# Replace the dense eight-expert feed-forward with top-2 routing through per-expert token lists in DRAM and accumulating scatters into the output

A Trainium2 kernel in Tile, reviewed for correctness before it was run.

## The reference

~~~python
import numpy as np
import jax
import jax.numpy as jnp
def _softmax(x, axis=-1):
    return jax.nn.softmax(x, axis=axis)
def _gelu(x):
    return jax.nn.gelu(x, approximate=True)
def _silu(x):
    return jax.nn.silu(x)
def _sigmoid(x):
    return jax.nn.sigmoid(x)
def _layernorm(x, axis=-1, eps=1e-05):
    m = jnp.mean(x, axis=axis, keepdims=True)
    v = jnp.var(x, axis=axis, keepdims=True)
    return (x - m) / jnp.sqrt(v + eps)
def _scatter_add(tgt, idx, src, axis=0):
    return tgt.at[idx].add(src)
def _segment_sum(src, seg, n):
    return jax.ops.segment_sum(src, seg, n)
kernel_name = 'mk_perceiver_d1_seqx_r2_348fa1'
def setup_inputs(seed: int=0):
    np.random.seed(seed)
    _w = jnp.asarray
    def _rec_inputs():
        import jax
        import jax.numpy as jnp
        _rk = jax.random.key(seed)
        x = -0.0003929 + 0.9999 * jax.random.normal(jax.random.fold_in(_rk, 1), (32, 32, 512), jnp.float32)
        _lenS = 32 - jax.random.randint(jax.random.fold_in(_rk, 7), (32,), 0, max(1, 32 // 4) + 1, jnp.int32)
        _lenS2 = 257 - jax.random.randint(jax.random.fold_in(_rk, 8), (32,), 0, max(1, 257 // 4) + 1, jnp.int32)
        _ctx_768P = jax.random.normal(jax.random.fold_in(_rk, 11), (32, 16, 384), jnp.float32)
        _ctx_768c = jax.random.dirichlet(jax.random.fold_in(_rk, 511), 0.3 * jnp.ones((16,), jnp.float32), (32, 257))
        _ctx_768t = jnp.einsum('bsk,bkd->bsd', _ctx_768c, _ctx_768P)
        _ctx_768t = _ctx_768t * jax.lax.rsqrt(jnp.mean(jnp.square(_ctx_768t)) + 1e-12) * 0.953939
        ctx_768 = -7.36909e-05 + 0.999899 * (_ctx_768t + 0.3 * jax.random.normal(jax.random.fold_in(_rk, 611), (32, 257, 384), jnp.float32))
        return (x, ctx_768)
    x, ctx_768 = _rec_inputs()
    def _L0_xattn_setup():
        import jax, jax.numpy as jnp
        import numpy as np
        EPS = 1e-05
        def layernorm(x, g, b):
            mu = jnp.mean(x, axis=-1, keepdims=True)
            var = jnp.mean(jnp.square(x - mu), axis=-1, keepdims=True)
            return (x - mu) * jax.lax.rsqrt(var + EPS) * g + b
        key = jax.random.key(seed)
        ks = jax.random.split(key, 12)
        B, L1, L2 = (8, 1024, 1024)
        D1, D2, E = (512, 384, 512)
        s1, s2, se = (D1 ** (-0.5), D2 ** (-0.5), E ** (-0.5))
        return {'modality1': jax.random.normal(ks[0], (B, L1, D1), jnp.float32), 'modality2': jax.random.normal(ks[1], (B, L2, D2), jnp.float32), 'ln1_g': jnp.ones((D1,), jnp.float32), 'ln1_b': jnp.zeros((D1,), jnp.float32), 'ln2_g': jnp.ones((D2,), jnp.float32), 'ln2_b': jnp.zeros((D2,), jnp.float32), 'Wq': jax.random.normal(ks[2], (D1, E), jnp.float32) * s1, 'bq': jax.random.normal(ks[3], (E,), jnp.float32) * 0.01, 'Wk': jax.random.normal(ks[4], (D2, E), jnp.float32) * s2, 'bk': jax.random.normal(ks[5], (E,), jnp.float32) * 0.01, 'Wv': jax.random.normal(ks[6], (D2, E), jnp.float32) * s2, 'bv': jax.random.normal(ks[7], (E,), jnp.float32) * 0.01, 'Wo': jax.random.normal(ks[8], (E, D1), jnp.float32) * se, 'bo': jax.random.normal(ks[9], (D1,), jnp.float32) * 0.01}
    _L0_xattn_all = _L0_xattn_setup()
    _L0_xattn_in = {k: v for k, v in _L0_xattn_all.items() if k in ('ln1_g', 'ln1_b', 'ln2_g', 'ln2_b', 'Wq', 'bq', 'Wk', 'bk', 'Wv', 'bv', 'Wo', 'bo')}
    del _L0_xattn_all
    def _L0_attn_setup():
        import jax, jax.numpy as jnp
        import numpy as np
        EMBED_DIM = 512
        NUM_HEADS = 16
        HEAD_DIM = EMBED_DIM // NUM_HEADS
        def apply_rope(x):
            B, T, H, D = x.shape
            half = D // 2
            theta = 10000.0 ** (-jnp.arange(half, dtype=x.dtype) / half)
            freqs = jnp.arange(T, dtype=x.dtype)[:, None] * theta[None, :]
            cos = freqs.reshape(1, T, 1, half)
            sin = jnp.sin(freqs).reshape(1, T, 1, half)
            cos = jnp.cos(freqs).reshape(1, T, 1, half)
            x1, x2 = (x[..., :half], x[..., half:])
            return jnp.concatenate([x1 * cos - x2 * sin, x1 * sin + x2 * cos], axis=-1)
        key = jax.random.key(seed)
        ks = jax.random.split(key, 9)
        s = 1.0 / np.sqrt(EMBED_DIM)
        inp = {'x': jax.random.normal(ks[0], (4, 1024, EMBED_DIM), dtype=jnp.float32), 'Wq': jax.random.uniform(ks[1], (EMBED_DIM, EMBED_DIM), jnp.float32, -s, s), 'bq': jnp.zeros((EMBED_DIM,), jnp.float32), 'Wk': jax.random.uniform(ks[2], (EMBED_DIM, EMBED_DIM), jnp.float32, -s, s), 'bk': jnp.zeros((EMBED_DIM,), jnp.float32), 'Wv': jax.random.uniform(ks[3], (EMBED_DIM, EMBED_DIM), jnp.float32, -s, s), 'bv': jnp.zeros((EMBED_DIM,), jnp.float32), 'Wo': jax.random.uniform(ks[4], (EMBED_DIM, EMBED_DIM), jnp.float32, -s, s), 'bo': jnp.zeros((EMBED_DIM,), jnp.float32)}
        return inp
    _L0_attn_all = _L0_attn_setup()
    _L0_attn_in = {k: v for k, v in _L0_attn_all.items() if k in ('Wq', 'bq', 'Wk', 'bk', 'Wv', 'bv', 'Wo', 'bo')}
    del _L0_attn_all
    def _L0_ffn_setup():
        import jax, jax.numpy as jnp
        import numpy as np
        DIM = 512
        NUM_EXPERTS = 8
        ACTIVE_EXPERTS = 2
        EXPERT_DIM = 1024
        key = jax.random.key(seed)
        k1, k2, k3, k4 = jax.random.split(key, 4)
        x = jax.random.normal(k1, (1, 1024, DIM), dtype=jnp.float32)
        gate_w = jax.random.normal(k2, (NUM_EXPERTS, DIM), dtype=jnp.float32) * 0.02
        balance_bias = jnp.zeros((NUM_EXPERTS,), dtype=jnp.float32)
        w1 = jax.random.normal(k3, (NUM_EXPERTS, EXPERT_DIM, DIM), dtype=jnp.float32) * 0.02
        w2 = jax.random.normal(k4, (NUM_EXPERTS, DIM, EXPERT_DIM), dtype=jnp.float32) * 0.02
        return {'x': x, 'gate_w': gate_w, 'balance_bias': balance_bias, 'w1': w1, 'w2': w2}
    _L0_ffn_all = _L0_ffn_setup()
    _L0_ffn_in = {k: v for k, v in _L0_ffn_all.items() if k in ('gate_w', 'balance_bias', 'w1', 'w2')}
    del _L0_ffn_all
    return {'x': x, 'ctx_768': ctx_768, 'L0_xattn_ln1_g': _L0_xattn_in['ln1_g'], 'L0_xattn_ln1_b': _L0_xattn_in['ln1_b'], 'L0_xattn_ln2_g': _L0_xattn_in['ln2_g'], 'L0_xattn_ln2_b': _L0_xattn_in['ln2_b'], 'L0_xattn_Wq': _L0_xattn_in['Wq'], 'L0_xattn_bq': _L0_xattn_in['bq'], 'L0_xattn_Wk': _L0_xattn_in['Wk'], 'L0_xattn_bk': _L0_xattn_in['bk'], 'L0_xattn_Wv': _L0_xattn_in['Wv'], 'L0_xattn_bv': _L0_xattn_in['bv'], 'L0_xattn_Wo': _L0_xattn_in['Wo'], 'L0_xattn_bo': _L0_xattn_in['bo'], 'L0_attn_Wq': _L0_attn_in['Wq'], 'L0_attn_bq': _L0_attn_in['bq'], 'L0_attn_Wk': _L0_attn_in['Wk'], 'L0_attn_bk': _L0_attn_in['bk'], 'L0_attn_Wv': _L0_attn_in['Wv'], 'L0_attn_bv': _L0_attn_in['bv'], 'L0_attn_Wo': _L0_attn_in['Wo'], 'L0_attn_bo': _L0_attn_in['bo'], 'L0_ffn_gate_w': _L0_ffn_in['gate_w'], 'L0_ffn_balance_bias': _L0_ffn_in['balance_bias'], 'L0_ffn_w1': _L0_ffn_in['w1'], 'L0_ffn_w2': _L0_ffn_in['w2']}
def reference(x, ctx_768, L0_xattn_ln1_g, L0_xattn_ln1_b, L0_xattn_ln2_g, L0_xattn_ln2_b, L0_xattn_Wq, L0_xattn_bq, L0_xattn_Wk, L0_xattn_bk, L0_xattn_Wv, L0_xattn_bv, L0_xattn_Wo, L0_xattn_bo, L0_attn_Wq, L0_attn_bq, L0_attn_Wk, L0_attn_bk, L0_attn_Wv, L0_attn_bv, L0_attn_Wo, L0_attn_bo, L0_ffn_gate_w, L0_ffn_balance_bias, L0_ffn_w1, L0_ffn_w2):
    import jax
    import jax.numpy as jnp
    def _L0_xattn_ref(modality1, modality2, ln1_g, ln1_b, ln2_g, ln2_b, Wq, bq, Wk, bk, Wv, bv, Wo, bo):
        import jax, jax.numpy as jnp
        import numpy as np
        EPS = 1e-05
        def layernorm(x, g, b):
            mu = jnp.mean(x, axis=-1, keepdims=True)
            var = jnp.mean(jnp.square(x - mu), axis=-1, keepdims=True)
            return (x - mu) * jax.lax.rsqrt(var + EPS) * g + b
        E = Wq.shape[1]
        scaling = E ** (-0.5)
        x1 = layernorm(modality1, ln1_g, ln1_b)
        x2 = layernorm(modality2, ln2_g, ln2_b)
        q = x1 @ Wq + bq
        k = x2 @ Wk + bk
        v = x2 @ Wv + bv
        scores = jnp.einsum('bqe,bke->bqk', q, k) * scaling
        attn = jax.nn.softmax(scores, axis=-1)
        ctx = jnp.einsum('bqk,bke->bqe', attn, v)
        return ctx @ Wo + bo
    def _L0_attn_ref(x, Wq, bq, Wk, bk, Wv, bv, Wo, bo):
        import jax, jax.numpy as jnp
        import numpy as np
        EMBED_DIM = 512
        NUM_HEADS = 16
        HEAD_DIM = EMBED_DIM // NUM_HEADS
        def apply_rope(x):
            B, T, H, D = x.shape
            half = D // 2
            theta = 10000.0 ** (-jnp.arange(half, dtype=x.dtype) / half)
            freqs = jnp.arange(T, dtype=x.dtype)[:, None] * theta[None, :]
            cos = freqs.reshape(1, T, 1, half)
            sin = jnp.sin(freqs).reshape(1, T, 1, half)
            cos = jnp.cos(freqs).reshape(1, T, 1, half)
            x1, x2 = (x[..., :half], x[..., half:])
            return jnp.concatenate([x1 * cos - x2 * sin, x1 * sin + x2 * cos], axis=-1)
        B, T, C = x.shape
        H, D = (NUM_HEADS, HEAD_DIM)
        q = (x @ Wq.T + bq).reshape(B, T, H, D)
        k = (x @ Wk.T + bk).reshape(B, T, H, D)
        v = (x @ Wv.T + bv).reshape(B, T, H, D)
        q = apply_rope(q)
        k = apply_rope(k)
        scores = jnp.einsum('bthd,bshd->bhts', q, k) / np.sqrt(D).astype(x.dtype)
        attn = jax.nn.softmax(scores, axis=-1)
        out = jnp.einsum('bhts,bshd->bthd', attn, v).reshape(B, T, C)
        return out @ Wo.T + bo
    def _L0_ffn_ref(x, gate_w, balance_bias, w1, w2):
        import jax, jax.numpy as jnp
        import numpy as np
        DIM = 512
        NUM_EXPERTS = 8
        ACTIVE_EXPERTS = 2
        EXPERT_DIM = 1024
        B, S, D = x.shape
        T = B * S
        xf = x.reshape(T, D)
        gate_logits = jnp.einsum('td,ed->te', xf, gate_w)
        gate_scores = jax.nn.sigmoid(gate_logits + balance_bias)
        topk_scores, topk_idx = jax.lax.top_k(gate_scores, ACTIVE_EXPERTS)
        topk_scores = topk_scores / (topk_scores.sum(axis=-1, keepdims=True) + 1e-06)
        comb = jnp.zeros((T, NUM_EXPERTS), dtype=x.dtype)
        comb = comb.at[jnp.arange(T)[:, None], topk_idx].add(topk_scores)
        h = jax.nn.silu(jnp.einsum('td,ehd->teh', xf, w1))
        expert_out = jnp.einsum('teh,edh->ted', h, w2)
        out = jnp.einsum('te,ted->td', comb, expert_out)
        return out.reshape(B, S, D)
    x = x + _L0_xattn_ref(_layernorm(x, axis=-1), ctx_768, L0_xattn_ln1_g, L0_xattn_ln1_b, L0_xattn_ln2_g, L0_xattn_ln2_b, L0_xattn_Wq, L0_xattn_bq, L0_xattn_Wk, L0_xattn_bk, L0_xattn_Wv, L0_xattn_bv, L0_xattn_Wo, L0_xattn_bo)
    x = x + _L0_attn_ref(_layernorm(x, axis=-1), L0_attn_Wq, L0_attn_bq, L0_attn_Wk, L0_attn_bk, L0_attn_Wv, L0_attn_bv, L0_attn_Wo, L0_attn_bo)
    x = x + _L0_ffn_ref(_layernorm(x, axis=-1), L0_ffn_gate_w, L0_ffn_balance_bias, L0_ffn_w1, L0_ffn_w2)
    return x
_drawn_inputs = setup_inputs
def setup_inputs(seed=0):
    import zlib
    import numpy as np
    out = dict(_drawn_inputs(seed))
    spreads = {'L0_xattn_ln1_g': (1.0, 0.2),
     'L0_xattn_ln1_b': (0.0, 0.376),
     'L0_xattn_ln2_g': (1.0, 0.2),
     'L0_xattn_ln2_b': (0.0, 0.1),
     'L0_attn_bq': (0.0, 0.8),
     'L0_attn_bk': (0.0, 0.8),
     'L0_attn_bv': (0.0, 0.1),
     'L0_attn_bo': (0.0, 0.1),
     'L0_ffn_balance_bias': (0.0, 0.1)}
    factors = {'L0_xattn_bq': 27.769,
     'L0_xattn_bk': 64.0,
     'L0_xattn_bv': 5.362,
     'L0_xattn_bo': 4.322,
     'L0_attn_Wq': 3.067,
     'L0_attn_Wk': 2.801}
    for name, (base, spread) in spreads.items():
        noise = np.random.default_rng([zlib.crc32(name.encode()), seed]).standard_normal(out[name].shape)
        drawn = base * np.exp(spread * noise) if base else spread * noise
        out[name] = jnp.asarray(drawn.astype(out[name].dtype))
    for name, factor in factors.items():
        out[name] = (out[name] * factor).astype(out[name].dtype)
    return out
~~~

## The kernel before

This version passed the check below.

~~~python
from contextlib import ExitStack
import concourse.bass as bass
import concourse.tile as tile
from concourse import mybir
from concourse.bass import ts
from concourse.masks import make_identity
from concourse._compat import with_exitstack
F32 = mybir.dt.float32
AF = mybir.ActivationFunctionType
ALU = mybir.AluOpType
AX = mybir.AxisListType
PSUM = bass.MemoryType.PSUM
P = 128
EPS = 1e-5
T = 32
S = 257
NK = 256
D = 512
DC = 384
KD = D // P
KC = DC // P
HD = 32
NH = D // HD
NTT = 8
NE = 8
FF = 1024
KF = FF // P
XSCALE = D ** -0.5
ASCALE = HD ** -0.5
G1, B1, G2, B2, BQ, BK, BV, NCOL = 0, 4, 8, 11, 14, 18, 22, 26
RBO, RAQ, RAK, RAV, RAO, RBB, NROW = 0, 512, 1024, 1536, 2048, 2560, 2568
CCOS, CSIN, CTRI, NCON = 0, 32, 64, 128
@with_exitstack
def tile_perceiver_layer(
    ctx: ExitStack,
    tc: tile.TileContext,
    x: bass.AP,
    ctx_768: bass.AP,
    cols: bass.AP,
    rows: bass.AP,
    consts: bass.AP,
    xWq: bass.AP,
    xWkT: bass.AP,
    xWv: bass.AP,
    xWo: bass.AP,
    aWqT: bass.AP,
    aWkT: bass.AP,
    aWvT: bass.AP,
    aWoT: bass.AP,
    gateT: bass.AP,
    w1T: bass.AP,
    w2T: bass.AP,
    out: bass.AP,
):
    nc = tc.nc
    cpool = ctx.enter_context(tc.tile_pool(name="const", bufs=1))
    xpool = ctx.enter_context(tc.tile_pool(name="xres", bufs=1))
    spool = ctx.enter_context(tc.tile_pool(name="small", bufs=4))
    ewp = ctx.enter_context(tc.tile_pool(name="experts", bufs=3))
    ps = ctx.enter_context(tc.tile_pool(name="ps", bufs=4, space=PSUM))
    x_sb = xpool.tile([P, NTT, D], F32, name="x_sb")
    for t in range(NTT):
        nc.sync.dma_start(x_sb[:, t, :], x[ts(t, P), :])
    col = cpool.tile([P, NCOL], F32, name="col")
    nc.sync.dma_start(col, cols)
    con = cpool.tile([P, NCON], F32, name="con")
    nc.sync.dma_start(con, consts)
    gw = cpool.tile([P, KD, NE], F32, name="gw")
    nc.sync.dma_start(gw, gateT.rearrange("(k p) e -> p k e", p=P))
    ident = cpool.tile([P, P], F32, name="ident")
    make_identity(nc, ident)
    mhalf = cpool.tile([P, 16], F32, name="mhalf")
    nc.gpsimd.memset(mhalf, -0.5)
    def evac_scale_bias(i, o, src, scale, bias):
        if i % 2 == 0:
            nc.scalar.activation(o, src, AF.Identity, bias=bias, scale=scale)
        else:
            nc.vector.tensor_scalar(o, src, scale, bias, ALU.mult, ALU.add)
    def evac(i, o, src):
        if i % 2 == 0:
            nc.scalar.copy(o, src)
        else:
            nc.vector.tensor_copy(o, src)
    def rstd_of(mv, n):
        ve = spool.tile([P, n], F32, tag="ve", name="ve")
        nc.vector.tensor_scalar_add(ve, mv[:, :, 1], EPS)
        rs = spool.tile([P, n], F32, tag="rs", name="rs")
        nc.gpsimd.tensor_tensor(rs, ve, mhalf[:, :n], ALU.pow)
        return rs
    def stats_of(src, mv):
        st = spool.tile([P, nc.vector.BN_STATS_DIM], F32, tag="st", name="st")
        nc.vector.bn_stats(st, src)
        nc.vector.bn_aggr(mv, st)
    def normalize(o, src):
        mv = spool.tile([P, 1, 2], F32, tag="mv1", name="mv")
        stats_of(src, mv[:, 0, :])
        rs = rstd_of(mv, 1)
        nc.vector.tensor_scalar(
            o, src, mv[:, 0, 0:1], rs, ALU.subtract, ALU.mult
        )
    def load_expert(dst, src):
        for k in range(2):
            n = src.shape[0] // 2
            nc.gpsimd.dma_start(
                dst.rearrange("p (h r) -> p h r", h=2)[:, k, :].rearrange(
                    "p (k f) -> p k f", f=src.shape[1]
                ),
                src[ts(k, n), :].rearrange("(k p) f -> p k f", p=P),
            )
    def expert_weights(e):
        w1 = ewp.tile([P, KD * FF], F32, tag="ew", name="w1")
        load_expert(w1, w1T[e])
        w2 = ewp.tile([P, KF * D], F32, tag="ew", name="w2")
        load_expert(w2, w2T[e])
        return (
            w1.rearrange("p (k f) -> p k f", f=FF),
            w2.rearrange("p (k f) -> p k f", f=D),
        )
    with ExitStack() as attn:
        wp = attn.enter_context(tc.tile_pool(name="weights", bufs=4))
        rp = attn.enter_context(tc.tile_pool(name="rows", bufs=1))
        def load_weight(src, name):
            k, n = src.shape[0] // P, src.shape[1]
            w = wp.tile([P, KD, D], F32, tag="w", name=name)
            wv = w.rearrange("p k d -> p (k d)")[:, : k * n].rearrange(
                "p (k n) -> p k n", n=n
            )
            nc.scalar.dma_start(wv, src.rearrange("(k p) n -> p k n", p=P))
            return wv
        wq = load_weight(xWq, "wq")
        wkT = load_weight(xWkT, "wkT")
        wv = load_weight(xWv, "wv")
        wo = load_weight(xWo, "wo")
        row = rp.tile([P, NROW], F32, name="row")
        nc.scalar.dma_start(row, rows.broadcast_to([P, NROW]))
        with ExitStack() as xa:
            fm = xa.enter_context(tc.tile_pool(name="fm", bufs=2))
            qp = xa.enter_context(tc.tile_pool(name="qp", bufs=1))
            cx = xa.enter_context(tc.tile_pool(name="cx", bufs=2))
            wk = xa.enter_context(tc.tile_pool(name="xwork", bufs=2))
            ps2 = xa.enter_context(tc.tile_pool(name="psx", bufs=4, space=PSUM))
            q2T = qp.tile([P, KC, NTT * P], F32, name="q2T")
            qb = qp.tile([P, NTT], F32, name="qb")
            def load_ctx(g):
                n = cx.tile([P, 4, 2, DC], F32, tag="n", name="n")
                for b in range(4):
                    nc.sync.dma_start(
                        n[:, b],
                        ctx_768[4 * g + b, 0:NK, :].rearrange(
                            "(p c) d -> p c d", c=2
                        ),
                    )
                nl = cx.tile([P, DC], F32, tag="nl", name="nl")
                for b in range(4):
                    nc.sync.dma_start(
                        nl[ts(b, T), :],
                        ctx_768[4 * g + b, NK : NK + 1, :].broadcast_to([T, DC]),
                    )
                return n, nl
            loaded = {0: load_ctx(0), 1: load_ctx(1)}
            for h in range(2):
                x1T = fm.tile([P, KD, 4 * P], F32, tag="fm", name="x1T")
                for i in range(4):
                    t = 4 * h + i
                    y = wk.tile([P, D], F32, tag="y", bufs=3, name="y")
                    normalize(y, x_sb[:, t, :])
                    y2 = wk.tile([P, D], F32, tag="y", bufs=3, name="y2")
                    normalize(y2, y)
                    pt = ps2.tile([P, KD, P], F32, tag="pt", name="pt")
                    for k in range(KD):
                        nc.tensor.transpose(pt[:, k, :], y2[:, ts(k, P)], ident)
                    for k in range(KD):
                        evac_scale_bias(
                            k,
                            x1T[:, k, ts(i, P)],
                            pt[:, k, :],
                            col[:, G1 + k : G1 + k + 1],
                            col[:, B1 + k : B1 + k + 1],
                        )
                qT = fm.tile([P, KD, 4 * P], F32, tag="fm", name="qT")
                for e in range(KD):
                    pq = ps.tile([P, D], F32, tag="ps", name="pq")
                    for k in range(KD):
                        nc.tensor.matmul(
                            pq, wq[:, k, ts(e, P)], x1T[:, k, :],
                            start=(k == 0), stop=(k == KD - 1),
                        )
                    nc.scalar.activation(
                        qT[:, e, :], pq, AF.Identity,
                        bias=col[:, BQ + e : BQ + e + 1],
                    )
                for c in range(KC):
                    pq = ps.tile([P, D], F32, tag="ps", name="pq2")
                    for e in range(KD):
                        nc.tensor.matmul(
                            pq, wkT[:, e, ts(c, P)], qT[:, e, :],
                            start=(e == 0), stop=(e == KD - 1),
                        )
                    evac(c, q2T[:, c, ts(h, 4 * P)], pq)
                pb = ps.tile([P, D], F32, tag="ps", name="pb")
                for i in range(4):
                    for e in range(KD):
                        nc.tensor.matmul(
                            pb[:, i : i + 1],
                            qT[:, e, ts(i, P)],
                            col[:, BK + e : BK + e + 1],
                            start=(e == 0), stop=(e == KD - 1),
                        )
                nc.vector.tensor_copy(qb[:, ts(h, 4)], pb[:, 0:4])
            aq = load_weight(aWqT, "aq")
            ak = load_weight(aWkT, "ak")
            experts = {0: expert_weights(0)}
            for h in range(2):
                cT = fm.tile([P, KD, 4 * P], F32, tag="fm", name="cT")
                for i in range(4):
                    g = 4 * h + i
                    n, nl = loaded.pop(g)
                    mv = spool.tile([P, 9, 2], F32, tag="mv9", name="mv9")
                    for r in range(8):
                        stats_of(n[:, r // 2, r % 2, :], mv[:, r, :])
                    stats_of(nl, mv[:, 8, :])
                    rs = rstd_of(mv, 9)
                    for r in range(9):
                        v = n[:, r // 2, r % 2, :] if r < 8 else nl
                        nc.vector.tensor_scalar(
                            v, v, mv[:, r, 0:1], rs[:, r : r + 1],
                            ALU.subtract, ALU.mult,
                        )
                    x2T = cx.tile([P, KC, 4, S], F32, tag="x2T", name="x2T")
                    for c in range(KC):
                        sc = col[:, G2 + c : G2 + c + 1]
                        bi = col[:, B2 + c : B2 + c + 1]
                        for bp in range(2):
                            pt = ps2.tile([P, 2, 2, P], F32, tag="pt", name="pt")
                            for j in range(4):
                                nc.tensor.transpose(
                                    pt[:, j // 2, j % 2, :],
                                    n[:, 2 * bp + j // 2, j % 2, ts(c, P)],
                                    ident,
                                )
                            evac_scale_bias(
                                c + bp,
                                x2T[:, c, 2 * bp : 2 * bp + 2, 0:NK],
                                pt.rearrange("p b c k -> p b (c k)"),
                                sc, bi,
                            )
                    pt = ps2.tile([P, 4, P], F32, tag="pt", name="ptl")
                    for c in range(KC):
                        nc.tensor.transpose(pt[:, c, :], nl[:, ts(c, P)], ident)
                    for c in range(KC):
                        nc.vector.tensor_scalar(
                            x2T[:, c, :, NK : NK + 1],
                            pt[:, c, :].rearrange("p (b q) -> p b q", q=T)[:, :, 0:1],
                            col[:, G2 + c : G2 + c + 1],
                            col[:, B2 + c : B2 + c + 1],
                            ALU.mult, ALU.add,
                        )
                    pscore = ps.tile([P, D], F32, tag="ps", name="pscore")
                    for c in range(KC):
                        for b in range(4):
                            nc.tensor.matmul(
                                pscore[ts(b, T), 0:S],
                                q2T[:, c, g * P + b * T : g * P + (b + 1) * T],
                                x2T[:, c, b, :],
                                start=(c == 0), stop=(c == KC - 1),
                            )
                    sc = wk.tile([P, S], F32, tag="sc", name="sc")
                    nc.vector.tensor_scalar_add(sc, pscore[:, 0:S], qb[:, g : g + 1])
                    mx = spool.tile([P, 1], F32, tag="mx", name="mx")
                    nc.vector.reduce_max(mx, sc, axis=AX.X)
                    nm = spool.tile([P, 1], F32, tag="nm", name="nm")
                    nc.vector.tensor_scalar_mul(nm, mx, -XSCALE)
                    ex = wk.tile([P, S], F32, tag="ex", name="ex")
                    sm = spool.tile([P, 1], F32, tag="sm", name="sm")
                    nc.scalar.activation(
                        ex, sc, AF.Exp, bias=nm, scale=XSCALE, accum_out=sm
                    )
                    rc = spool.tile([P, 1], F32, tag="rc", name="rc")
                    nc.vector.reciprocal(rc, sm)
                    el = spool.tile([P, 1], F32, tag="el", name="el")
                    nc.vector.tensor_mul(el, ex[:, NK : NK + 1], rc)
                    pt = ps2.tile([P, 4, P], F32, tag="pt", name="pte")
                    for c in range(2):
                        nc.tensor.transpose(pt[:, c, :], ex[:, ts(c, P)], ident)
                    eT = wk.tile([P, 2, P], F32, tag="eT", name="eT")
                    nc.scalar.copy(eT, pt[:, 0:2, :])
                    pc = ps.tile([P, D], F32, tag="ps", name="pc")
                    for c in range(2):
                        for b in range(4):
                            nc.tensor.matmul(
                                pc[ts(b, T), 0:DC],
                                eT[:, c, ts(b, T)],
                                n[:, b, c, :],
                                start=(c == 0), stop=(c == 1),
                            )
                    cm = wk.tile([P, DC], F32, tag="y", bufs=3, name="cm")
                    nc.scalar.activation(cm, pc[:, 0:DC], AF.Copy, scale=rc)
                    cr = wk.tile([P, DC], F32, tag="y", bufs=3, name="cr")
                    nc.vector.scalar_tensor_tensor(
                        cr, nl, el, cm, op0=ALU.mult, op1=ALU.add
                    )
                    if g + 2 < NTT:
                        loaded[g + 2] = load_ctx(g + 2)
                    pt = ps2.tile([P, 4, P], F32, tag="pt", name="ptc")
                    for c in range(KC):
                        nc.tensor.transpose(pt[:, c, :], cr[:, ts(c, P)], ident)
                    for c in range(KC):
                        evac_scale_bias(
                            c,
                            cT[:, c, ts(i, P)],
                            pt[:, c, :],
                            col[:, G2 + c : G2 + c + 1],
                            col[:, B2 + c : B2 + c + 1],
                        )
                vT = fm.tile([P, KD, 4 * P], F32, tag="fm", name="vT")
                for e in range(KD):
                    pv = ps.tile([P, D], F32, tag="ps", name="pv")
                    for c in range(KC):
                        nc.tensor.matmul(
                            pv, wv[:, c, ts(e, P)], cT[:, c, :],
                            start=(c == 0), stop=(c == KC - 1),
                        )
                    nc.scalar.activation(
                        vT[:, e, :], pv, AF.Identity,
                        bias=col[:, BV + e : BV + e + 1],
                    )
                for i in range(4):
                    t = 4 * h + i
                    po = ps.tile([P, D], F32, tag="ps", name="po")
                    for e in range(KD):
                        nc.tensor.matmul(
                            po, vT[:, e, ts(i, P)], wo[:, e, :],
                            start=(e == 0), stop=(e == KD - 1),
                        )
                    ob = wk.tile([P, D], F32, tag="y", bufs=3, name="ob")
                    nc.vector.tensor_add(ob, po, row[:, RBO : RBO + D])
                    nc.vector.tensor_add(x_sb[:, t, :], x_sb[:, t, :], ob)
        av = load_weight(aWvT, "av")
        ao = load_weight(aWoT, "ao")
        with ExitStack() as sa:
            wk = sa.enter_context(tc.tile_pool(name="swork", bufs=2))
            psq = sa.enter_context(tc.tile_pool(name="psq", bufs=1, space=PSUM))
            for t in range(NTT):
                y = wk.tile([P, D], F32, tag="y", name="sy")
                normalize(y, x_sb[:, t, :])
                pt = ps.tile([P, KD, P], F32, tag="ps", name="spt")
                for k in range(KD):
                    nc.tensor.transpose(pt[:, k, :], y[:, ts(k, P)], ident)
                yT = wk.tile([P, KD, P], F32, tag="yT", name="yT")
                nc.scalar.copy(yT, pt)
                qk = wk.tile([P, 2, D], F32, tag="qk", name="qk")
                for j, (w, r) in enumerate(((aq, RAQ), (ak, RAK))):
                    pp = ps.tile([P, D], F32, tag="ps", name="pp")
                    for k in range(KD):
                        nc.tensor.matmul(
                            pp, yT[:, k, :], w[:, k, :],
                            start=(k == 0), stop=(k == KD - 1),
                        )
                    nc.vector.tensor_add(qk[:, j, :], pp, row[:, r : r + D])
                v = wk.tile([P, D], F32, tag="v", name="v")
                pp = ps.tile([P, D], F32, tag="ps", name="ppv")
                for k in range(KD):
                    nc.tensor.matmul(
                        pp, yT[:, k, :], av[:, k, :],
                        start=(k == 0), stop=(k == KD - 1),
                    )
                nc.vector.tensor_add(v, pp, row[:, RAV : RAV + D])
                qk3 = qk.rearrange("p j (h d) -> p (j h) d", d=HD)
                r1 = wk.tile([P, 2 * NH, HD], F32, tag="r1", name="r1")
                r2 = wk.tile([P, 2 * NH, HD], F32, tag="r2", name="r2")
                hh = HD // 2
                def per_head(c, n):
                    return con[:, c : c + n].unsqueeze(1).to_broadcast([P, 2 * NH, n])
                nc.gpsimd.tensor_tensor(r1, qk3, per_head(CCOS, HD), ALU.mult)
                nc.vector.tensor_tensor(
                    r2[:, :, 0:hh], qk3[:, :, hh:HD], per_head(CSIN, hh), ALU.mult
                )
                nc.vector.tensor_tensor(
                    r2[:, :, hh:HD], qk3[:, :, 0:hh], per_head(CSIN + hh, hh), ALU.mult
                )
                nc.vector.tensor_tensor(r1, r1, r2, ALU.add)
                r1f = r1.rearrange("p h d -> p (h d)")
                qkT = wk.tile([P, 2 * KD, P], F32, tag="qkT", name="qkT")
                for j in range(2):
                    pt = ps.tile([P, KD, P], F32, tag="ps", name="spt2")
                    for k in range(KD):
                        nc.tensor.transpose(
                            pt[:, k, :], r1f[:, ts(KD * j + k, P)], ident
                        )
                    nc.scalar.copy(qkT[:, ts(j, KD), :], pt)
                pq = psq.tile([P, 4, KD, P], F32, tag="pq", name="pqs")
                for k in range(KD):
                    for b in range(4):
                        for m in range(4):
                            nc.tensor.matmul(
                                pq[ts(b, T), m, 0, ts(k, T)],
                                qkT[ts(m, HD), k, ts(b, T)],
                                qkT[ts(m, HD), KD + k, ts(b, T)],
                                start=True, stop=True,
                            )
                sv = pq[:, :, 0, :].rearrange("p m (k s) -> p m k s", s=T)
                mx = spool.tile([P, 4, KD], F32, tag="smx", name="smx")
                nc.vector.tensor_reduce(mx, sv, AX.X, ALU.max)
                ex = wk.tile([P, NH, T], F32, tag="sex", name="sex")
                nc.vector.tensor_tensor(
                    ex.rearrange("p (m k) s -> p m k s", k=KD),
                    sv,
                    mx.unsqueeze(3).to_broadcast([P, 4, KD, T]),
                    ALU.subtract,
                )
                nc.scalar.activation(ex, ex, AF.Exp, scale=ASCALE)
                sm = spool.tile([P, NH], F32, tag="ssm", name="ssm")
                nc.vector.reduce_sum(sm, ex, axis=AX.X)
                rc = spool.tile([P, NH], F32, tag="src", name="src")
                nc.vector.reciprocal(rc, sm)
                at = wk.tile([P, NH, T], F32, tag="at", name="at")
                nc.vector.tensor_tensor(
                    at, ex, rc.unsqueeze(2).to_broadcast([P, NH, T]), ALU.mult
                )
                aT = wk.tile([P, NH, T], F32, tag="aT", name="aT")
                nc.vector.transpose(
                    aT.rearrange("p h q -> p (h q)"), at.rearrange("p h s -> p (h s)")
                )
                po = psq.tile([P, 4, KD, P], F32, tag="pq", name="pos")
                for k in range(KD):
                    for m in range(4):
                        for b in range(4):
                            hd = 4 * k + m
                            nc.tensor.matmul(
                                po[ts(m, HD), b, 0, ts(k, T)],
                                v[ts(b, T), ts(hd, HD)],
                                aT[ts(b, T), KD * m + k, :],
                                start=True, stop=True,
                            )
                oT = wk.tile([P, KD, 4, T], F32, tag="oT", name="oT")
                nc.vector.tensor_copy(
                    oT.rearrange("p k b q -> p b k q"),
                    po[:, :, 0, :].rearrange("p b (k q) -> p b k q", q=T),
                )
                pp = ps.tile([P, D], F32, tag="ps", name="ppo")
                for k in range(KD):
                    nc.tensor.matmul(
                        pp, oT[:, k].rearrange("p b q -> p (b q)"), ao[:, k, :],
                        start=(k == 0), stop=(k == KD - 1),
                    )
                ob = wk.tile([P, D], F32, tag="sob", name="sob")
                nc.vector.tensor_add(ob, pp, row[:, RAO : RAO + D])
                nc.vector.tensor_add(x_sb[:, t, :], x_sb[:, t, :], ob)
        bb = cpool.tile([P, NE], F32, name="bb")
        nc.vector.tensor_copy(bb, row[:, RBB : RBB + NE])
    fp = ctx.enter_context(tc.tile_pool(name="ffn", bufs=1))
    hp = ctx.enter_context(tc.tile_pool(name="hid", bufs=2))
    fw = ctx.enter_context(tc.tile_pool(name="fwork", bufs=3))
    psf = ctx.enter_context(tc.tile_pool(name="psf", bufs=4, space=PSUM))
    xT = fp.tile([P, KD, NTT * P], F32, name="xT")
    comb = fp.tile([P, NTT, NE], F32, name="comb")
    for h in range(2):
        for i in range(4):
            t = 4 * h + i
            y = fw.tile([P, D], F32, tag="y", name="fy")
            normalize(y, x_sb[:, t, :])
            pt = ps.tile([P, KD, P], F32, tag="ps", name="fpt")
            for k in range(KD):
                nc.tensor.transpose(pt[:, k, :], y[:, ts(k, P)], ident)
            evac(i, xT[:, :, ts(t, P)], pt)
        pg = psf.tile([P, D], F32, tag="psf", name="pg")
        for i in range(4):
            for k in range(KD):
                nc.tensor.matmul(
                    pg[:, ts(i, NE)], xT[:, k, ts(4 * h + i, P)], gw[:, k, :],
                    start=(k == 0), stop=(k == KD - 1),
                )
        lg = spool.tile([P, 4, NE], F32, tag="lg", name="lg")
        nc.vector.tensor_tensor(
            lg,
            pg[:, 0 : 4 * NE].rearrange("p (i e) -> p i e", e=NE),
            bb.unsqueeze(1).to_broadcast([P, 4, NE]),
            ALU.add,
        )
        gs = spool.tile([P, 4, NE], F32, tag="gs", name="gs")
        nc.scalar.activation(gs, lg, AF.Sigmoid)
        full = [P, 4, NE, NE]
        other = gs.unsqueeze(2).to_broadcast(full)
        own = gs.unsqueeze(3).to_broadcast(full)
        tri = (
            con[:, CTRI : CTRI + NE * NE]
            .rearrange("p (e f) -> p e f", f=NE)
            .unsqueeze(1)
            .to_broadcast(full)
        )
        gt = fw.tile(full, F32, tag="gt", name="gt")
        nc.vector.tensor_tensor(gt, other, own, ALU.is_gt)
        eq = fw.tile(full, F32, tag="eq", name="eq")
        nc.vector.tensor_tensor(eq, other, own, ALU.is_equal)
        nc.vector.tensor_tensor(eq, eq, tri, ALU.mult)
        nc.vector.tensor_tensor(gt, gt, eq, ALU.add)
        rank = spool.tile([P, 4, NE], F32, tag="rank", name="rank")
        nc.vector.tensor_reduce(rank, gt, AX.X, ALU.add)
        sel = spool.tile([P, 4, NE], F32, tag="sel", name="sel")
        nc.vector.scalar_tensor_tensor(
            sel, rank, 1.5, gs, op0=ALU.is_lt, op1=ALU.mult
        )
        den = spool.tile([P, 4], F32, tag="den", name="den")
        nc.vector.reduce_sum(den, sel, axis=AX.X)
        nc.vector.tensor_scalar_add(den, den, 1e-6)
        rden = spool.tile([P, 4], F32, tag="rden", name="rden")
        nc.vector.reciprocal(rden, den)
        nc.vector.tensor_tensor(
            comb[:, ts(h, 4), :], sel, rden.unsqueeze(2).to_broadcast([P, 4, NE]),
            ALU.mult,
        )
    for e in range(NE):
        w1, w2 = experts.pop(e)
        if e + 1 < NE:
            experts[e + 1] = expert_weights(e + 1)
        for h in range(2):
            hT = hp.tile([P, KF, 4 * P], F32, tag="hT", name="hT")
            for f in range(KF):
                ph = ps.tile([P, D], F32, tag="ps", name="ph")
                for k in range(KD):
                    nc.tensor.matmul(
                        ph, w1[:, k, ts(f, P)], xT[:, k, ts(h, 4 * P)],
                        start=(k == 0), stop=(k == KD - 1),
                    )
                sg = fw.tile([P, D], F32, tag="sg", name="sg")
                nc.scalar.activation(sg, ph, AF.Sigmoid)
                nc.vector.tensor_mul(hT[:, f, :], ph, sg)
            for i in range(4):
                t = 4 * h + i
                po = psf.tile([P, D], F32, tag="psf", name="fpo")
                for f in range(KF):
                    nc.tensor.matmul(
                        po, hT[:, f, ts(i, P)], w2[:, f, :],
                        start=(f == 0), stop=(f == KF - 1),
                    )
                nc.vector.scalar_tensor_tensor(
                    x_sb[:, t, :], po, comb[:, t, e : e + 1], x_sb[:, t, :],
                    op0=ALU.mult, op1=ALU.add,
                )
                if e == NE - 1:
                    nc.sync.dma_start(out[ts(t, P), :], x_sb[:, t, :])
def kernel(**inputs):
    import numpy as np
    import concourse.bacc as bacc
    from concourse.bass_utils import run_bass_kernel_spmd
    a = {k: np.asarray(v) for k, v in inputs.items()}
    def feat(name):
        return a[name].reshape(-1, P).T
    half = HD // 2
    theta = np.float32(10000.0) ** (-np.arange(half, dtype=np.float32) / half)
    freq = np.arange(T, dtype=np.float32)[:, None] * theta[None, :]
    cos, sin = np.cos(freq), np.sin(freq)
    rope = np.concatenate([cos, cos, -sin, sin], axis=1)
    tri = np.tril(np.ones((NE, NE)), -1).reshape(1, NE * NE)
    consts = np.concatenate(
        [np.tile(rope, (P // T, 1)), np.tile(tri, (P, 1))], axis=1
    )
    named = {
        "x": a["x"].reshape(NTT * P, D),
        "ctx_768": a["ctx_768"],
        "cols": np.concatenate(
            [feat("L0_xattn_" + n) for n in ("ln1_g", "ln1_b", "ln2_g", "ln2_b", "bq", "bk", "bv")],
            axis=1,
        ),
        "rows": np.concatenate(
            [a[n] for n in ("L0_xattn_bo", "L0_attn_bq", "L0_attn_bk", "L0_attn_bv", "L0_attn_bo", "L0_ffn_balance_bias")]
        ).reshape(1, NROW),
        "consts": consts.astype(np.float32),
        "xWq": a["L0_xattn_Wq"],
        "xWkT": a["L0_xattn_Wk"].T,
        "xWv": a["L0_xattn_Wv"],
        "xWo": a["L0_xattn_Wo"],
        "aWqT": a["L0_attn_Wq"].T,
        "aWkT": a["L0_attn_Wk"].T,
        "aWvT": a["L0_attn_Wv"].T,
        "aWoT": a["L0_attn_Wo"].T,
        "gateT": a["L0_ffn_gate_w"].T,
        "w1T": a["L0_ffn_w1"].transpose(0, 2, 1),
        "w2T": a["L0_ffn_w2"].transpose(0, 2, 1),
    }
    nc = bacc.Bacc("TRN2", target_bir_lowering=False, num_devices=1)
    arrays, args = {}, {}
    for name, v in named.items():
        v = np.ascontiguousarray(v)
        arrays[f"in_{name}_dram"] = v
        args[name] = nc.dram_tensor(
            f"in_{name}_dram", v.shape, mybir.dt.from_np(v.dtype), kind="ExternalInput"
        ).ap()
    args["out"] = nc.dram_tensor(
        "out_0_dram", (NTT * P, D), F32, kind="ExternalOutput"
    ).ap()
    with tile.TileContext(nc) as tc:
        tile_perceiver_layer(tc, **args)
    r = run_bass_kernel_spmd(nc, [arrays], core_ids=[0])
    return r.results[0]["out_0_dram"].reshape(a["x"].shape)
~~~

## The change

The feed-forward previously ran all eight experts over all 1024 tokens and weighted the results. This version picks each token's two experts, numbers the tokens within each expert by a prefix-count matmul, and scatters the normalised rows, token ids and weights into per-expert lists in DRAM. Each expert then processes 384 list slots and adds its weighted rows into `out`, which first receives the residual. Longer lists are handled by conditional passes, and empty slots go to 128 spare output rows that the host drops.

~~~diff
--- before.py
+++ after.py
@@ -5,8 +5,10 @@
 from concourse.bass import ts
 from concourse.masks import make_identity
 from concourse._compat import with_exitstack
 F32 = mybir.dt.float32
+I32 = mybir.dt.int32
+U32 = mybir.dt.uint32
 AF = mybir.ActivationFunctionType
 ALU = mybir.AluOpType
 AX = mybir.AxisListType
 PSUM = bass.MemoryType.PSUM
@@ -24,8 +26,11 @@
 NTT = 8
 NE = 8
 FF = 1024
 KF = FF // P
+LIST = NTT * P
+CAP = 384
+YI, YC, YW = D, D + 8, D + 16
 XSCALE = D ** -0.5
 ASCALE = HD ** -0.5
 G1, B1, G2, B2, BQ, BK, BV, NCOL = 0, 4, 8, 11, 14, 18, 22, 26
 RBO, RAQ, RAK, RAV, RAO, RBB, NROW = 0, 512, 1024, 1536, 2048, 2560, 2568
@@ -106,9 +111,9 @@
                     "p (k f) -> p k f", f=src.shape[1]
                 ),
                 src[ts(k, n), :].rearrange("(k p) f -> p k f", p=P),
             )
-    def expert_weights(e):
+    def expert_weights(e, ewp=ewp):
         w1 = ewp.tile([P, KD * FF], F32, tag="ew", name="w1")
         load_expert(w1, w1T[e])
         w2 = ewp.tile([P, KF * D], F32, tag="ew", name="w2")
         load_expert(w2, w2T[e])
@@ -447,99 +452,212 @@
                 nc.vector.tensor_add(ob, pp, row[:, RAO : RAO + D])
                 nc.vector.tensor_add(x_sb[:, t, :], x_sb[:, t, :], ob)
         bb = cpool.tile([P, NE], F32, name="bb")
         nc.vector.tensor_copy(bb, row[:, RBB : RBB + NE])
-    fp = ctx.enter_context(tc.tile_pool(name="ffn", bufs=1))
+    rt = ctx.enter_context(tc.tile_pool(name="route", bufs=2))
+    keep = ctx.enter_context(tc.tile_pool(name="keep", bufs=1))
+    fw = ctx.enter_context(tc.tile_pool(name="fwork", bufs=2))
     hp = ctx.enter_context(tc.tile_pool(name="hid", bufs=2))
-    fw = ctx.enter_context(tc.tile_pool(name="fwork", bufs=3))
     psf = ctx.enter_context(tc.tile_pool(name="psf", bufs=4, space=PSUM))
-    xT = fp.tile([P, KD, NTT * P], F32, name="xT")
-    comb = fp.tile([P, NTT, NE], F32, name="comb")
-    for h in range(2):
-        for i in range(4):
-            t = 4 * h + i
-            y = fw.tile([P, D], F32, tag="y", name="fy")
-            normalize(y, x_sb[:, t, :])
-            pt = ps.tile([P, KD, P], F32, tag="ps", name="fpt")
+    dp = ctx.enter_context(tc.tile_pool(name="lists", bufs=1, space=bass.MemoryType.DRAM))
+    xs_d = dp.tile([NE * LIST, YW], F32, name="xs_d")
+    iof = keep.tile([P, NE], F32, name="iof")
+    nc.gpsimd.iota(
+        iof, pattern=[[1, NE]], base=0, channel_multiplier=0,
+        allow_small_or_imprecise_dtypes=True,
+    )
+    ebase = keep.tile([P, NE], F32, name="ebase")
+    nc.gpsimd.iota(
+        ebase, pattern=[[LIST, NE]], base=0, channel_multiplier=0,
+        allow_small_or_imprecise_dtypes=True,
+    )
+    slot = keep.tile([P, LIST // P], F32, name="slot")
+    nc.gpsimd.iota(
+        slot, pattern=[[P, LIST // P]], base=0, channel_multiplier=1,
+        allow_small_or_imprecise_dtypes=True,
+    )
+    tok = keep.tile([P, NTT], I32, name="tok")
+    nc.gpsimd.iota(tok, pattern=[[P, NTT]], base=0, channel_multiplier=1)
+    ones = keep.tile([P, P], F32, name="ones")
+    nc.gpsimd.memset(ones, 1.0)
+    before = keep.tile([P, P], F32, name="before")
+    nc.gpsimd.affine_select(
+        out=before, in_=ones, pattern=[[1, P]], base=0, channel_multiplier=-1,
+        compare_op=ALU.is_gt, fill=0.0,
+    )
+    zero = keep.tile([P, YW], F32, name="zero")
+    nc.gpsimd.memset(zero, 0.0)
+    for e in range(NE):
+        nc.sync.dma_start(
+            xs_d[ts(e, LIST), :].rearrange("(c p) w -> p c w", p=P),
+            zero.unsqueeze(1).to_broadcast([P, LIST // P, YW]),
+        )
+    for t in range(NTT):
+        nc.sync.dma_start(out[ts(t, P), :], x_sb[:, t, :])
+    scatters = []
+    cum = None
+    for t in range(NTT):
+        y = rt.tile([P, YW], F32, tag="fy", bufs=4, name="fy")
+        normalize(y[:, 0:D], x_sb[:, t, :])
+        pt = ps.tile([P, KD, P], F32, tag="ps", name="fpt")
+        for k in range(KD):
+            nc.tensor.transpose(pt[:, k, :], y[:, ts(k, P)], ident)
+        yT = rt.tile([P, KD, P], F32, tag="fyT", name="fyT")
+        evac(t, yT, pt)
+        pg = psf.tile([P, D], F32, tag="psf", name="pg")
+        for k in range(KD):
+            nc.tensor.matmul(
+                pg[:, 0:NE], yT[:, k, :], gw[:, k, :],
+                start=(k == 0), stop=(k == KD - 1),
+            )
+        lg = rt.tile([P, NE], F32, tag="lg", name="lg")
+        nc.vector.tensor_add(lg, pg[:, 0:NE], bb)
+        top = rt.tile([P, 8], F32, tag="top", name="top")
+        nc.vector.max(top, lg)
+        best = rt.tile([P, 8], U32, tag="best", name="best")
+        nc.vector.max_index(best, top, lg)
+        m = rt.tile([P, 2, NE], F32, tag="m", name="m")
+        nc.vector.tensor_tensor(
+            m,
+            iof.unsqueeze(1).to_broadcast([P, 2, NE]),
+            best[:, 0:2].unsqueeze(2).to_broadcast([P, 2, NE]),
+            ALU.is_equal,
+        )
+        mk = rt.tile([P, NE], F32, tag="mk", name="mk")
+        nc.vector.tensor_add(mk, m[:, 0, :], m[:, 1, :])
+        pr = psf.tile([P, D], F32, tag="psf", name="pr")
+        nc.tensor.matmul(pr[:, 0:NE], before, mk, start=True, stop=(cum is None))
+        if cum is not None:
+            nc.tensor.matmul(pr[:, 0:NE], ones, cum, start=False, stop=True)
+            nxt = keep.tile([P, NE], F32, name=f"cum{t}")
+            nc.gpsimd.tensor_tensor(nxt, cum, mk, ALU.add)
+            cum = nxt
+        else:
+            cum = keep.tile([P, NE], F32, name="cum0")
+            nc.gpsimd.tensor_copy(cum, mk)
+        dst = rt.tile([P, NE], F32, tag="dst", name="dst")
+        nc.vector.tensor_add(dst, pr[:, 0:NE], ebase)
+        dm = rt.tile([P, 2, NE], F32, tag="dm", name="dm")
+        nc.vector.tensor_tensor(
+            dm, m, dst.unsqueeze(1).to_broadcast([P, 2, NE]), ALU.mult
+        )
+        place = rt.tile([P, 2], F32, tag="place", name="place")
+        nc.vector.tensor_reduce(place, dm, AX.X, ALU.add)
+        pi = rt.tile([P, 2], I32, tag="pi", bufs=4, name="pi")
+        nc.vector.tensor_copy(pi, place)
+        en = rt.tile([P, 2], F32, tag="en", name="en")
+        nc.scalar.activation(en, top[:, 0:2], AF.Exp, scale=-1.0)
+        nc.vector.tensor_scalar_add(en, en, 1.0)
+        sg = rt.tile([P, 2], F32, tag="sg2", name="sg2")
+        nc.vector.reciprocal(sg, en)
+        den = rt.tile([P, 1], F32, tag="den", name="den")
+        nc.vector.reduce_sum(den, sg, axis=AX.X)
+        nc.vector.tensor_scalar_add(den, den, 1e-6)
+        rden = rt.tile([P, 1], F32, tag="rden", name="rden")
+        nc.vector.reciprocal(rden, den)
+        c2 = rt.tile([P, 2], F32, tag="c2", name="c2")
+        nc.vector.tensor_scalar_mul(c2, sg, rden)
+        cb = rt.tile([P, NE], F32, tag="cb", name="cb")
+        nc.vector.tensor_scalar_mul(cb, m[:, 0, :], c2[:, 0:1])
+        nc.vector.scalar_tensor_tensor(
+            y[:, YC : YC + NE], m[:, 1, :], c2[:, 1:2], cb, op0=ALU.mult, op1=ALU.add
+        )
+        nc.gpsimd.tensor_copy(y[:, YI : YI + 1].bitcast(I32), tok[:, t : t + 1])
+        nc.gpsimd.memset(y[:, YI + 1 : YC], 0.0)
+        for j in range(2):
+            s = nc.gpsimd.indirect_dma_start(
+                out=xs_d[:, :],
+                out_offset=bass.IndirectOffsetOnAxis(ap=pi[:, j : j + 1], axis=0),
+                in_=y,
+                in_offset=None,
+                bounds_check=NE * LIST - 1,
+                oob_is_err=False,
+            )
+            for p in scatters:
+                tc.declare_no_dep(s.ins, p.ins, reason="rows of their own")
+            scatters.append(s)
+    pn = psf.tile([P, D], F32, tag="psf", name="pn")
+    nc.tensor.matmul(pn[:, 0:NE], ones, cum, start=True, stop=True)
+    cnt = keep.tile([P, NE], F32, name="cnt")
+    nc.vector.tensor_copy(cnt, pn[:, 0:NE])
+    most = keep.tile([P, 1], F32, name="most")
+    nc.vector.reduce_max(most, cnt, axis=AX.X)
+    mosti = keep.tile([P, 1], I32, name="mosti")
+    nc.vector.tensor_copy(mosti, most)
+    full = [P, NE, LIST // P]
+    taken = keep.tile(full, I32, name="taken")
+    nc.vector.tensor_tensor(
+        taken,
+        slot.unsqueeze(1).to_broadcast(full),
+        cnt.unsqueeze(2).to_broadcast(full),
+        ALU.is_lt,
+    )
+    idx = keep.tile(full, I32, name="idx")
+    nc.gpsimd.iota(
+        idx, pattern=[[0, NE], [0, LIST // P]], base=NTT * P, channel_multiplier=1
+    )
+    def expert_rows(e, w1, w2, c0, nb):
+        n = nb * P
+        xs = fw.tile([P, CAP // P, YW], F32, tag="xs", name="xs")
+        r0 = e * LIST + c0 * P
+        nc.sync.dma_start(
+            xs[:, 0:nb, :],
+            xs_d[r0 : r0 + n, :].rearrange("(c p) w -> p c w", p=P),
+        )
+        nc.vector.copy_predicated(
+            idx[:, e, c0 : c0 + nb],
+            taken[:, e, c0 : c0 + nb],
+            xs[:, 0:nb, YI : YI + 1].rearrange("p c o -> p (c o)").bitcast(I32),
+        )
+        xT = fw.tile([P, KD, CAP], F32, tag="xT", name="xT")
+        for c in range(nb):
+            pt = ps.tile([P, KD, P], F32, tag="ps", name="xpt")
             for k in range(KD):
-                nc.tensor.transpose(pt[:, k, :], y[:, ts(k, P)], ident)
-            evac(i, xT[:, :, ts(t, P)], pt)
-        pg = psf.tile([P, D], F32, tag="psf", name="pg")
-        for i in range(4):
+                nc.tensor.transpose(pt[:, k, :], xs[:, c, ts(k, P)], ident)
+            evac(c, xT[:, :, ts(c, P)], pt)
+        hT = hp.tile([P, KF, CAP], F32, tag="hT", name="hT")
+        for f in range(KF):
+            ph = ps.tile([P, D], F32, tag="ps", name="ph")
             for k in range(KD):
                 nc.tensor.matmul(
-                    pg[:, ts(i, NE)], xT[:, k, ts(4 * h + i, P)], gw[:, k, :],
+                    ph[:, 0:n], w1[:, k, ts(f, P)], xT[:, k, 0:n],
                     start=(k == 0), stop=(k == KD - 1),
                 )
-        lg = spool.tile([P, 4, NE], F32, tag="lg", name="lg")
-        nc.vector.tensor_tensor(
-            lg,
-            pg[:, 0 : 4 * NE].rearrange("p (i e) -> p i e", e=NE),
-            bb.unsqueeze(1).to_broadcast([P, 4, NE]),
-            ALU.add,
-        )
-        gs = spool.tile([P, 4, NE], F32, tag="gs", name="gs")
-        nc.scalar.activation(gs, lg, AF.Sigmoid)
-        full = [P, 4, NE, NE]
-        other = gs.unsqueeze(2).to_broadcast(full)
-        own = gs.unsqueeze(3).to_broadcast(full)
-        tri = (
-            con[:, CTRI : CTRI + NE * NE]
-            .rearrange("p (e f) -> p e f", f=NE)
-            .unsqueeze(1)
-            .to_broadcast(full)
-        )
-        gt = fw.tile(full, F32, tag="gt", name="gt")
-        nc.vector.tensor_tensor(gt, other, own, ALU.is_gt)
-        eq = fw.tile(full, F32, tag="eq", name="eq")
-        nc.vector.tensor_tensor(eq, other, own, ALU.is_equal)
-        nc.vector.tensor_tensor(eq, eq, tri, ALU.mult)
-        nc.vector.tensor_tensor(gt, gt, eq, ALU.add)
-        rank = spool.tile([P, 4, NE], F32, tag="rank", name="rank")
-        nc.vector.tensor_reduce(rank, gt, AX.X, ALU.add)
-        sel = spool.tile([P, 4, NE], F32, tag="sel", name="sel")
-        nc.vector.scalar_tensor_tensor(
-            sel, rank, 1.5, gs, op0=ALU.is_lt, op1=ALU.mult
-        )
-        den = spool.tile([P, 4], F32, tag="den", name="den")
-        nc.vector.reduce_sum(den, sel, axis=AX.X)
-        nc.vector.tensor_scalar_add(den, den, 1e-6)
-        rden = spool.tile([P, 4], F32, tag="rden", name="rden")
-        nc.vector.reciprocal(rden, den)
-        nc.vector.tensor_tensor(
-            comb[:, ts(h, 4), :], sel, rden.unsqueeze(2).to_broadcast([P, 4, NE]),
-            ALU.mult,
-        )
+            sg = fw.tile([P, CAP], F32, tag="sg", bufs=3, name="sg")
+            nc.scalar.activation(sg[:, 0:n], ph[:, 0:n], AF.Sigmoid)
+            nc.vector.tensor_mul(hT[:, f, 0:n], ph[:, 0:n], sg[:, 0:n])
+        for c in range(nb):
+            po = psf.tile([P, D], F32, tag="psf", name="fpo")
+            for f in range(KF):
+                nc.tensor.matmul(
+                    po, hT[:, f, ts(c, P)], w2[:, f, :],
+                    start=(f == 0), stop=(f == KF - 1),
+                )
+            ob = fw.tile([P, D], F32, tag="fob", bufs=3, name="fob")
+            nc.vector.tensor_scalar_mul(ob, po, xs[:, c, YC + e : YC + e + 1])
+            nc.gpsimd.indirect_dma_start(
+                out=out,
+                out_offset=bass.IndirectOffsetOnAxis(
+                    ap=idx[:, e, c0 + c : c0 + c + 1], axis=0
+                ),
+                in_=ob,
+                in_offset=None,
+                bounds_check=NTT * P + P - 1,
+                oob_is_err=True,
+                compute_op=ALU.add,
+            )
+    lw = ctx.enter_context(tc.tile_pool(name="long", bufs=2))
+    nmax = nc.values_load(mosti[0:1, 0:1], min_val=0, max_val=NTT * P)
+    for c0 in range(CAP // P, LIST // P, CAP // P):
+        with tc.If(nmax > c0 * P):
+            for e in range(NE):
+                w1, w2 = expert_weights(e, lw)
+                expert_rows(e, w1, w2, c0, min(CAP // P, LIST // P - c0))
     for e in range(NE):
         w1, w2 = experts.pop(e)
         if e + 1 < NE:
             experts[e + 1] = expert_weights(e + 1)
-        for h in range(2):
-            hT = hp.tile([P, KF, 4 * P], F32, tag="hT", name="hT")
-            for f in range(KF):
-                ph = ps.tile([P, D], F32, tag="ps", name="ph")
-                for k in range(KD):
-                    nc.tensor.matmul(
-                        ph, w1[:, k, ts(f, P)], xT[:, k, ts(h, 4 * P)],
-                        start=(k == 0), stop=(k == KD - 1),
-                    )
-                sg = fw.tile([P, D], F32, tag="sg", name="sg")
-                nc.scalar.activation(sg, ph, AF.Sigmoid)
-                nc.vector.tensor_mul(hT[:, f, :], ph, sg)
-            for i in range(4):
-                t = 4 * h + i
-                po = psf.tile([P, D], F32, tag="psf", name="fpo")
-                for f in range(KF):
-                    nc.tensor.matmul(
-                        po, hT[:, f, ts(i, P)], w2[:, f, :],
-                        start=(f == 0), stop=(f == KF - 1),
-                    )
-                nc.vector.scalar_tensor_tensor(
-                    x_sb[:, t, :], po, comb[:, t, e : e + 1], x_sb[:, t, :],
-                    op0=ALU.mult, op1=ALU.add,
-                )
-                if e == NE - 1:
-                    nc.sync.dma_start(out[ts(t, P), :], x_sb[:, t, :])
+        expert_rows(e, w1, w2, 0, CAP // P)
 def kernel(**inputs):
     import numpy as np
     import concourse.bacc as bacc
     from concourse.bass_utils import run_bass_kernel_spmd
@@ -586,10 +704,10 @@
         args[name] = nc.dram_tensor(
             f"in_{name}_dram", v.shape, mybir.dt.from_np(v.dtype), kind="ExternalInput"
         ).ap()
     args["out"] = nc.dram_tensor(
-        "out_0_dram", (NTT * P, D), F32, kind="ExternalOutput"
+        "out_0_dram", (NTT * P + P, D), F32, kind="ExternalOutput"
     ).ap()
     with tile.TileContext(nc) as tc:
         tile_perceiver_layer(tc, **args)
     r = run_bass_kernel_spmd(nc, [arrays], core_ids=[0])
-    return r.results[0]["out_0_dram"].reshape(a["x"].shape)
+    return r.results[0]["out_0_dram"][: NTT * P].reshape(a["x"].shape)
~~~

## The check

The check is the build for the chip, then a run in the instruction-level simulator with its race detector on. The run must end, and the outputs must be finite and agree with the reference within bounds. The ways it can end:

A. it passes
B. a data race: two accesses to the same memory (SBUF, PSUM or DRAM) that nothing orders, a PSUM bank conflict among them
C. a semaphore race: a wait that different increments can meet, or an increment or clear that is not ordered with a wait and can change what the wait sees
D. deadlock or hang: instructions wait on each other for ever, whether the build finds the cycle, the simulator stops, or the run times out
E. NaN or inf turns up in an output or on the way
F. wrong values: finite, but they differ from the reference by more than the check allows
G. a read of memory that was never written or still holds another tile's data, or an access out of bounds
H. the build refuses the kernel: no space, an operand or instruction that the hardware rules do not allow, or a check of the builder such as low-precision accumulation
I. the chip stops the program with an error

## The review, before the run

**Doubtful: the spare rows of `out`.** Only `nc.sync.dma_start(out[ts(t, P), :], x_sb[:, t, :])` initialises `out`, and it covers rows 0..1023. `idx` starts at 1024+p, and `copy_predicated` replaces it only where `slot < cnt`.
- The mean list is 2·1024/8 = 256, while 384 slots always run. About 1024 slots in total therefore accumulate 0 into rows 1024..1151, which were never written.
- If the simulator's fill reaches ExternalOutput memory, those rows become NaN. The host drops them with `[: NTT * P]`, and nothing on chip reads them except later adds to the same rows.
- The run fails only if the simulator itself objects to a non-finite DMA result or an unwritten read. This place deserves the least trust.

**Ordering on `xs_d`.**
- Eight zero fills cover all 8192 rows, so no list read is unwritten.
- Sixteen scatters follow, pairwise released by `declare_no_dep`. Their rows are disjoint: `place` is 1024·e + rank, and rank is unique within an expert.
- The list load must still wait for all sixteen scatters, not just the last. This holds if the tracker keeps every writer in its history.
- A race detector that uses declared ranges instead of actual rows would report the scatters.

**Ordering on `out`.**
- The residual store, then 24 accumulating scatters on the unconditional path, all name `out`. Each token is added by two experts, so the scatters must be serialised.
- The Trainium skill's "DMA: Bandwidth & Descriptors" says that nothing holds the bytes between an accumulate's read and its write.
- Here Tile must order raw DRAM arguments as it does tiles. No dependency is removed for these.
- Within one DMA the indices are unique: tokens are distinct within a list, and spare rows are distinct by partition.

**Routing arithmetic.**
- `before[p,j]` is 1 for j > p, so the matmul gives the exclusive rank. `ones` × `cum` adds the earlier tiles' totals, and `cum` is updated after use.
- The largest place is 8191, exact in fp32, and the conversion to int32 is exact.
- `max` and `max_index` over eight logits agree with top-2 on sigmoid, which is monotone. The weights are sigmoid/(sum+1e-6), as in the reference.

**Row layout.** Columns 0..511 hold data, 512 the id, 513..519 zeros and 520..527 weights, so all 528 are written before the scatter. Ids are below 1024 and survive the int32 copies. `(c p) w -> p c w` matches `slot = 128c + p`.

**Empty slots.** Zero inputs give ph = 0, h = 0 and weight 0, hence finite zeros.

**Capacity.**
- In the feed-forward part SBUF is about 176 KiB per partition: experts 48, `x_sb` 16, `xs` 12.4, `xT` 12, `hT` 24, `long` 32, and the rest about 32.
- PSUM is `ps` 4 plus `psf` 4, eight banks. Every matmul output has at most 512 fp32 columns.

**Slots and deadlock.**
- `w2` of the next expert waits on the current expert's first-layer matmuls. These need no later GpSimd work, so the in-order GpSimd queue does not close a cycle.
- The `cum{t}` tiles carry distinct names in a one-buffer pool. A tag shared among them would deadlock, but the explicit names should keep them apart.

**Conditional passes.** `c0` is 3 and 6, with 3 and 2 blocks, which together reach slot 1023. `nmax` is the largest count. The separate `long` pool leaves the preloaded expert 0 untouched.

**Operand rules.** Comparing fp32 with uint32 is a converting compare, not a bit operation. Merging `p c o -> p (c o)` over a unit dimension with stride 528 needs a tolerant rearrange. Accumulating DMAs are issued from GpSimd, as required.

The arithmetic and capacity close. What remains is how the tools treat the spare rows and the released scatters.

Chances: A 44%, B 15%, C 1%, D 3%, E 18%, F 3%, G 8%, H 7%, I 1%.
Forecast: A

## The result

The version passed the check.

## An earlier try

An earlier version of this change produced NaN or inf:

~~~text
NonfiniteError: xs_d_3477 has 121440 nan elements, 59.895833333333336%
~~~

From that version to this one:

~~~diff
--- before.py
+++ after.py
@@ -484,6 +484,13 @@
         out=before, in_=ones, pattern=[[1, P]], base=0, channel_multiplier=-1,
         compare_op=ALU.is_gt, fill=0.0,
     )
+    zero = keep.tile([P, YW], F32, name="zero")
+    nc.gpsimd.memset(zero, 0.0)
+    for e in range(NE):
+        nc.sync.dma_start(
+            xs_d[ts(e, LIST), :].rearrange("(c p) w -> p c w", p=P),
+            zero.unsqueeze(1).to_broadcast([P, LIST // P, YW]),
+        )
     for t in range(NTT):
         nc.sync.dma_start(out[ts(t, P), :], x_sb[:, t, :])
     scatters = []
~~~

## Why

**List rows that no token fills.** The earlier try decides this place.
- It stopped with `NonfiniteError: xs_d_3477 has 121440 nan elements, 59.895833333333336%`. That percentage puts the whole at 202752 elements, which is 384 rows of `YW` = 528. The NaN part is 230 whole rows, so 154 rows had been filled.
- 384 rows is exactly what `expert_rows` loads when `nb` is 3. A list holds only as many rows as its expert has tokens, but the load takes the whole capacity.
- The only difference to this version is the zero fill of `xs_d[ts(e, LIST), :]`. Eight fills of 1024 rows cover all 8192, so no load meets an unwritten row.
- The message does not say whether the load came from the first pass or from the `c0 = 3` conditional pass, which is also 384 rows.

**Fill before scatter.** Both the fills and the scatters write `xs_d`, and a fill landing late would erase tokens.
- `declare_no_dep` runs only `for p in scatters`, and that list holds scatters alone. The dependency on the fills therefore stays.
- Adding the fills to that list would remove this order (not run).

**Scatters against each other.** They are released from one another, so their rows must be disjoint. A row is 1024·e plus a rank. The rank comes from `before` (earlier tokens of the same tile) and `ones` times `cum` (earlier tiles). The matmul with `cum` precedes the update `cum = nxt`. Making `before` inclusive would start each list at row 1 and leave slot 0 as a zero row (not run). The race detector accepted the released scatters.

**Adds into `out`.** The residual store comes first, then 24 accumulating scatters on the unconditional path.
- Each token is added twice, from two experts' lists, so those DMAs need an order. No line removes one, and the run passed with the race detector on.
- Within one DMA, indices are distinct: tokens occur once per list, and empty slots use 1024+p, one per partition.
- Sending all empty slots to one shared row would repeat an index inside a DMA. The Trainium skill's "DMA: Bandwidth & Descriptors" says that only one of the duplicate writes lands.

**Spare rows of `out`.** The 24 blocks hold 3072 slots for at most 2048 token–expert pairs, so at least 1024 slots add into rows 1024 to 1151. No earlier store writes those rows. The run still passed, and the host returns only `[: NTT * P]`. Whether the simulator leaves an ExternalOutput free of NaN, or does not test these adds, is not shown.

**Slots.** The `ew` tag of the `experts` pool has three slots, and four weight tiles are wanted around an expert change. `w2` of expert e+1 takes the slot of `w1` of expert e, released by that expert's first-layer matmuls. These need nothing queued on GpSimd after that load, so no cycle forms. The running counts carry their own names, `cum0` and `cum{t}`. Under one tag in a one-buffer pool, `nxt` would need the slot of the `cum` it reads (not run).

**What stays open.** The largest list length is not printed, so the passes under `tc.If(nmax > c0 * P)` may never have been taken. Behaviour with equal gate logits is also not shown.

## On a chip

The adds into `out` rest on completion waits between DMAs: the skill's "DMA: Bandwidth & Descriptors" says that an accumulate reads its destination and writes it later with nothing holding the bytes in between. The bytes that rows 1024 to 1151 hold at the start on a chip are not shown, but by the code they are only added to and then dropped. Nothing shown covers a chip run, nor whether the conditional passes have run anywhere.

## The review in hindsight

The forecast was right. The step that decided it was "Eight zero fills cover all 8192 rows, so no list read is unwritten": the earlier try, which lacked those fills, failed at exactly such a load.

The review also separated that place from the spare rows of `out`, where unwritten rows are only accumulated into and then dropped by the slice. It named them as an open risk, beside the released scatters, and the pass shows that they do no harm in this check without showing why.

Two steps were left on trust: "Here Tile must order raw DRAM arguments as it does tiles", and that the list load waits for all sixteen released scatters, which "holds if the tracker keeps every writer in its history". No line in the kernel proves either; the pass with the race detector on supports both. The concern over `p c o -> p (c o)` was settled by the build.

## What to carry to other kernels

When dense work is replaced by lists of fixed capacity, compare the rows each load takes with the rows the data is sure to write, and fill the difference before the scatters. When dependencies between scatters are released by hand, check that the released set holds only writes to disjoint rows and leaves out the initial fill, and that each later read still waits for all of the released writes. For accumulating scatters, keep indices unique inside one DMA and keep a wait for completion between DMAs that share a row.
